# A change to a kernel

A Trainium2 kernel in raw Bass. Each change is traced through the code before it is run; then its result is given, and at the end why.

## The inputs

From the reference program:

~~~python
kernel_name = 'mk_xattn_seq_d1_seqx_r2_5eebc4'
~~~

The reference program's inputs, by name, type and shape:

~~~text
x: float32 [2, 2048, 512]
ctx_768: float32 [2, 77, 384]
mask_BxS2_if1: int32 [2, 77]
L0_xattn_Wq: float32 [512, 4096]
L0_xattn_Wk: float32 [384, 4096]
L0_xattn_Wv: float32 [384, 4096]
L0_xattn_Wo: float32 [4096, 512]
L0_xattn_gamma: float32 [512]
L0_xattn_beta: float32 [512]
~~~

## The kernel

This version passes the check below. Parts that the changes do not touch are left out, as marked.

~~~python
from contextlib import ExitStack
import concourse.bass as bass
from concourse import mybir
F32 = mybir.dt.float32
F32R = mybir.dt.float32r
I32 = mybir.dt.int32
ALU = mybir.AluOpType
ACT = mybir.ActivationFunctionType
AX_X = mybir.AxisListType.X
P = 128
BANK = 512
EPS = 1e-5
DMA_INC = 16
HALF_LOWEST = -3.0e38
PAD_FROM = 96
STRIP = 32
class Shapes:
    def __init__(self, x_tiles, ctx_t, w_proj, w_out, mask):
# ... lines 19 to 23 left out
        self.batches, self.keys = mask.shape
# ... lines 25 to 27 left out
        self.row = self.heads * self.keys
        self.half = self.row // 2
# ... lines 30 to 32 left out
        self.kept_half = self.kept_row // 2
        self.slot = self.keys + self.keys % 2
        self.main = P // self.batches
        self.rest = self.keys - self.main
        self.rest_toks = self.batches * self.rest
        self.rest_rows = self.heads * self.rest
        self.key_t = -(-self.row // P)
        self.per_batch = self.tiles // self.batches
        assert self.toks == self.batches * self.keys and self.half <= BANK and self.heads % 2 == 0
        assert 2 * self.toks <= BANK and self.model <= BANK and self.dim_t == self.model_t == 4
        assert 0 < self.rest_toks <= STRIP and self.rest_rows <= P and self.heads * self.main == (self.key_t - 1) * P
        assert self.batches == 2 and self.kept % 2 == 0 and self.heads // 2 * self.slot <= BANK
def build(nc, x_tiles, x_rows, ctx_t, wk, wq_t, wv, wo, mask, gamma, beta, out, turned):
# ... lines 46 to 52 stand in the diff
    FREE_VW = 3
    FULL_PROJ, FULL_OUT = 3, 2
    RESTS_OF_VECTOR = (USES - 1,)
    STRIPS = P // STRIP
    NPAIRS = T // 2
    A11, A12, A22, S1, S2, S3, S4 = range(7)
# ... lines 59 to 61 left out
    KT = s.model_t // 2
    T_ORDER = (T1, T3, T2, T4)
# ... lines 64 to 67 left out
    with ExitStack() as stack:
        def sb(name, shape, dt=F32):
            return stack.enter_context(nc.sbuf_tensor(name, shape, dt))
        def sem(name):
            return stack.enter_context(nc.semaphore(name))
# ... lines 73 to 87 left out
        with ExitStack() as late:
            def lt(name, shape, dt=F32):
                return late.enter_context(nc.sbuf_tensor(name, shape, dt))
            xo_lo0 = lt("xo_lo0", [P, 7, KT, P], F32R)
            x_sum = lt("x_sum", [P, 4, KT, P])
            xo_hi0 = lt("xo_hi0", [P, 7, KT, P], F32R)
            xo_lo1 = lt("xo_lo1", [P, 7, KT, P], F32R)
# ... lines 95 to 101 stand in the diff
        with ExitStack() as raw:
            w_proj_sb = [raw.enter_context(nc.sbuf_tensor(f"w_proj{n}", [P, s.dim_t, s.ctx_t, P], F32))
                         for n in range(W_RING)]
# ... lines 105 to 116 left out
        def vw_and_proj(name, n):
            with ExitStack() as early:
                early.enter_context(nc.sbuf_tensor(f"vw_first{n}", [P, FREE_VW, s.batches, s.model], F32R))
                w_proj_hi.append(early.enter_context(nc.sbuf_tensor(f"w_proj_hi{n}", [P, s.dim_t, s.ctx_t, P], F32R)))
            with ExitStack() as early:
                early.enter_context(nc.sbuf_tensor(f"vw_taken{n}", [P, FREE_VW, s.batches, s.model], F32R))
# ... lines 123 to 130 left out
        with ExitStack() as spare:
            first_keys = spare.enter_context(nc.sbuf_tensor("first_keys", [P, s.dim_t, s.toks], F32))
# ... lines 133 to 137 left out
        t_hi1 = sb("t_hi1", [P, 3, KT, s.kept_half], F32R)
        sb("gap13", [P, 3 * KT * (s.half - s.kept_half)])
        t_hi, t_lo = [t_hi0, t_hi1], [t_lo0, t_lo1]
# ... lines 141 to 148 stand in the diff
        inv_sums = sb("inv_sums", [P, H])
        stats = sb("stats", [P, 15])
        mean_var = [sb(f"mean_var{n}", [P, 2]) for n in range(2)]
        rstd0 = sb("rstd0", [P, 1])
        with ExitStack() as early:
            def et(name, shape, dt=F32):
                return early.enter_context(nc.sbuf_tensor(name, shape, dt))
# ... lines 156 to 158 left out
            wo_lo_late = et("wo_lo_late", [P, s.model_t, s.dim_t, P], F32R)
            v_rest = [et(f"v_rest{n}", [P, s.dim_t, STRIP]) for n in range(2)]
            ctx_turned = et("ctx_turned", [P, s.ctx_t, s.toks])
# ... lines 162 to 170 stand in the diff
        kv_full = [prob1[:, 0:s.kept_row].rearrange("p (m k) -> p m k", m=s.dim_t),
# ... lines 172 to 178 stand in the diff
        pairs = [stack.enter_context(nc.psum_tensor(f"pair{n}", [P, 2, 512], F32)) for n in range(4)]
        ps_scores = pairs[1::-1]
        bank_a = ps_scores[0][:, 0, :]
        ps_pt = pairs[2]
        pt_blocks = ps_pt[:, :, :].rearrange("p a n -> p (a n)")[:, 0:s.key_t * P]\
# ... lines 184 to 187 left out
        HALF_HEADS = s.heads // 2
        slots = [pair[:, :, 0:HALF_HEADS * s.slot].rearrange("p a (h k) -> p a h k", k=s.slot) for pair in ps_scores]
        (scores_a, scores_e), (kept_a, kept_e) = [[slots[0][:, n, :, 0:keys] for n in range(2)] for keys in (s.keys, s.kept)]
# ... lines 191 to 209 left out
        pe_pt, pe_out = sem("pe_pt"), sem("pe_out")
# ... lines 211 to 214 left out
        act_exp, act_pt_hi = sem("act_exp"), sem("act_pt_hi")
# ... lines 216 to 218 left out
        act_exp_a, act_seed, act_x_in = sem("act_exp_a"), sem("act_seed"), sem("act_x_in")
        dve_mask, dve_ctx_lo, dve_o_lo = sem("dve_mask"), sem("dve_ctx_lo"), sem("dve_o_lo")
        dve_kv_lo, dve_rest = sem("dve_kv_lo"), sem("dve_rest")
        dve_a_lo, dve_vw_lo = sem("dve_a_lo"), sem("dve_vw_lo")
        dve_max, dve_inv, dve_prob = sem("dve_max"), sem("dve_inv"), sem("dve_prob")
        dve_pt_lo, dve_resid, dve_stats, dve_mv = sem("dve_pt_lo"), sem("dve_resid"), sem("dve_stats"), sem("dve_mv")
        pool_eps, dve_t, dve_t_lo = sem("pool_eps"), sem("dve_t"), sem("dve_t_lo")
        dve_comb, dve_half_max = sem("dve_comb"), sem("dve_half_max")
        dve_rel, dve_first_keys, act_last_key = sem("dve_rel"), sem("dve_first_keys"), sem("act_last_key")
        dve_centred, dve_last = sem("dve_centred"), sem("dve_last")
        pool_const, pool_p_lo = sem("pool_const"), sem("pool_p_lo")
        pool_rstd, pool_out = sem("pool_rstd"), sem("pool_out")
        pool_sum, pool_xo_lo = sem("pool_sum"), sem("pool_xo_lo")
# ... lines 232 to 238 stand in the diff
        def apart(p):
            return p < APART
# ... lines 241 to 244 left out
        def keys_put(p):
            return 3 if apart(p) else 4 if batch_of(p) == 0 else 6
# ... lines 247 to 274 left out
        def head_cols(t, half, h):
            rows = t[:, 2 * half:2 * half + 2, :, h * s.kept:(h + 1) * s.kept]
            apart = s.kept_row + (place(h, 1) - h) * s.kept
# ... lines 278 to 282 left out
        def block_of(chunk, tile, half):
            cols = slice(half * KT * P, (half + 1) * KT * P)
            return xt_in[chunk % XT_RING][:, tile, cols].rearrange("p (k q) -> p k q", q=P)
# ... lines 286 to 309 left out
        def mains_of(t):
            return t.rearrange("p (j k) -> p j k", k=2 * s.keys)[:, :, s.rest:s.rest + P]
# ... lines 312 to 327 left out
        def xo_lo_done(p, n):
            return SPLITS * p + n
# ... lines 330 to 352 left out
        def steps_of(n):
            at = T_ORDER.index(n)
# ... lines 355 to 358 left out
        def x_first(i):
            return FIRST_ON_X <= i <= T - 4 and i % 2 == 0
        def x_ahead(i):
            return sum(x_first(j) for j in range(i))
# ... lines 363 to 371 stand in the diff
            return 2 * p // s.per_batch
        def new_batch(p):
            return 2 * p % s.per_batch == 0
# ... lines 375 to 377 left out
        def _(sp):
            xt_v = x_tiles.rearrange("t p k q -> p t (k q)")
            x_v = x_rows.rearrange("(t p) n -> p t n", p=P)
            def load_xt(c):
                if c < XT_RING:
                    sp.wait_ge(dve_first_keys, 2)
# ... lines 384 to 395 left out
            def load_w_proj(u):
                src = (wk, wv)[u // H][u % H]
# ... lines 398 to 407 left out
            def load_w_out(u):
                src = (wq_t, wo)[u // H][u % H]
                if u >= W_RING:
                    sp.wait_ge(pe_outp, 2 * (u - W_RING + 1))
                if u == 0:
                    for half in range(2):
                        sp.dma_start(half_cols(w_out_sb[0], half), half_cols(src, half)).then_inc(ld_third[half], DMA_INC)
                else:
                    sp.dma_start(w_out_sb[u % W_RING][:, :, :, :], src).then_inc(ld_w_out[u % W_RING], DMA_INC)
            def store(t):
                sp.wait_ge(pool_out, t + 1)
                if t == LAST - 1:
                    sp.wait_ge(dve_last, 1)
# ... lines 421 to 440 stand in the diff
                sp.dma_start(rest_rows[place(h, 0) * rest_of:(place(h, 0) + 1) * rest_of, :, :],
                             strip_sb[0:rest_of, :, :]).then_inc(ld_rest, DMA_INC)
                for n in range(2):
                    b = 1 - n
                    to = place(h + n, b) * rest_of
                    sp.dma_start(rest_rows[to:to + rest_of, b, :], strip_sb[rest_of:2 * rest_of, n, :])\
                      .then_inc(ld_rest, DMA_INC)
            sp.dma_start(ctx_sb[:, :, :], ctx_t).then_inc(ld_ctx, DMA_INC)
            load_w_proj(0)
            for u in range(USES):
# ... lines 451 to 457 left out
                if u == H:
                    sp.dma_start(gamma_sb[:, :], gamma.partition_broadcast(P)).then_inc(ld_gamma, DMA_INC)
                    sp.dma_start(beta_sb[:, :], beta.partition_broadcast(P)).then_inc(ld_beta, DMA_INC)
# ... lines 461 to 464 left out
            sp.wait_ge(pe_outp, 2 * USES)
# ... lines 466 to 468 left out
                load_xt(c)
            for p in range(2, NPAIRS):
# ... lines 471 to 482 stand in the diff
                    sp.wait_ge(dve_last, 2)
                    sp.dma_start(out[t * P:(t + 1) * P, 0:COLS], out_sb[t % OUT_RING][:, 0:COLS])\
                      .then_inc(stored[t % OUT_RING], DMA_INC)
                else:
                    store(t)
            for n in range(OUT_RING):
                sp.wait_ge(stored[n], DMA_INC * len(range(n, T, OUT_RING)))
            sp.wait_ge(stored_last, DMA_INC)
        @block.tensor
        def _(pe):
            def open_gaps_of_e():
                pe.wait_ge(dve_prob, T - 1)
# ... lines 495 to 621 left out
            def first_product(p):
# ... lines 623 to 625 left out
                pe.wait_ge(pool_xo_lo, xo_lo_done(p, 1))
                product(p, kept_a, A11, right(a_hi, b, 0, 0), right(a_lo, b, 0, 0), False)
# ... lines 628 to 634 stand in the diff
                    pe.wait_ge(dve_comb, sums_before(p))
                product(p, kept_b, S2, t_at(t_hi, a_hi, T2, b), t_at(t_lo, a_lo, T2, b), apart(p))
            def product_s1(p):
# ... lines 638 to 644 stand in the diff
            def first_products(p):
                first_product(p)
                if apart(p):
# ... lines 648 to 654 left out
                pe.wait_ge(act_a11, p + 1)
                product(p, kept_a, A12, right(a_hi, b, 1, 0), right(a_lo, b, 1, 0), False)
# ... lines 657 to 663 stand in the diff
                product_s4(p)
                product_on_b(p)
            def product_s4(p):
                b = batch_of(p)
                pe.wait_ge(dve_comb, sums_before(p) + (2 if apart(p) else 1))
                product(p, kept_d if apart(p) else kept_e, S4, right(a_hi, b, 1, 1), right(a_lo, b, 1, 1), apart(p))
            def product_on_b(p):
                b = batch_of(p)
                pe.wait_ge(pool_xo_lo, xo_lo_done(p, 4))
                pe.wait_ge(dve_comb, sums_before(p) + (3 if apart(p) else 2))
                product(p, kept_b, A22, t_at(t_hi, a_hi, T4, b), t_at(t_lo, a_lo, T4, b), False)
# ... lines 675 to 681 stand in the diff
                for j in range(s.key_t - 1):
                    pe.transpose(ps_pt[:, j // 4, (j % 4) * P:(j % 4 + 1) * P], mains_of(prob[i % 2][:, :])[:, j, :],
# ... lines 684 to 687 left out
                mm.then_inc(pe_pt, 1)
            def rows_of(j):
                return P if j < s.key_t - 1 else s.rest_rows
            def out_rows(i):
                b = i // s.per_batch
                on_x = x_first(i)
                pe.wait_ge(dve_pt_lo, i + 1)
# ... lines 695 to 757 left out
            for p in range(2, NPAIRS):
# ... lines 759 to 765 left out
                    last_products(p)
                else:
# ... lines 768 to 774 stand in the diff
                    transpose_prob(a - 1)
                out_rows(a - 2)
# ... lines 777 to 783 left out
        def _(act):
            for w, ld, to in ((wk[0], ld_first, w_proj_sb[0]), (wk[1], ld_second, w_proj_sb[1])):
                for m in range(0, s.dim_t, 2):
                    act.dma_start(tile_cols(to, m), tile_cols(w, m)).then_inc(ld[m], DMA_INC)
# ... lines 788 to 805 left out
            def round_kv(u):
                if u >= 2:
                    act.wait_ge(pe_outp, 2 * (u - 1))
                to = first_keys if u == 0 else kv_full[u] if whole_out(u) else kv_split(u)
# ... lines 810 to 838 left out
            def split_rest(b):
                if b == 0:
                    act.wait_ge(ld_rest, strips_moved(H // 2))
                    act.wait_ge(dve_t_lo, len(T_PARTS))
                act.activation(vw_hi[0:s.rest_rows, s.key_t - 1, b, :], rest_rows[0:s.rest_rows, b, :], ACT.Copy)\
                   .then_inc(act_vw_hi, 1)
            def last_keys(p):
                act.wait_ge(dve_mask, 1)
                at = batch_of(p) * s.keys + s.kept
# ... lines 848 to 859 left out
                for heads in places:
                    over = low if len(heads.shape) == 2 else low.unsqueeze(1)
                    act.activation(heads, over.to_broadcast(list(heads.shape)), ACT.Copy, scale=2.0)\
                       .then_inc(act_last_key, 1)
            def seed(p):
                if p == 0:
                    act.wait_ge(dve_t, s.batches * T_STEPS[T4])
                    act.wait_ge(dve_t_lo, t_no[T2, s.batches - 1])
                    act.wait_ge(dve_mask, 1)
                else:
                    act.wait_ge(act_exp_a, p)
                b = batch_of(p)
# ... lines 872 to 893 stand in the diff
            def exps_second(p):
                i = 2 * p + 1
                act.wait_ge(dve_max, i + 1)
                for h in range(H):
                    cols = slice(h * s.keys, (h + 1) * s.keys)
                    src = c2[:, cols] if apart(p) else scores_bd[:, h // HALF_HEADS, h % HALF_HEADS, :]
                    e = act.activation(prob[i % 2][:, cols], src, ACT.Exp,
                                       bias=neg_max[i % 2][:, h:h + 1], accum_out=sums[i % 2][:, h:h + 1])
                e.then_inc(act_exp, 1)
            def round_t(n, b):
                act.wait_ge(dve_t, t_done(n, b))
                act.activation(t_at(t_hi, a_hi, n, b), t_sum(n, b), ACT.Copy).then_inc(act_t_hi, 1)
            def round_blocks(p):
# ... lines 907 to 921 left out
            def round_first_sums(p):
                act.wait_ge(pool_sum, 4 * p + 2)
                act.activation(xo_hi[p % 2][:, S1:S2 + 1, :, :], x_sum[:, 0:2, :, :], ACT.Copy).then_inc(act_xo_hi, 1)
            def round_later_sums(p):
                act.wait_ge(pool_sum, 4 * p + 4)
                act.activation(xo_hi[p % 2][:, S3:S4 + 1, :, :], x_sum[:, 2:4, :, :], ACT.Copy).then_inc(act_xo_hi, 1)
            def copy_a11(p):
                act.wait_ge(pe_prod, PRODUCTS * p + 1)
                if p > APART:
                    act.wait_ge(act_exp, 2 * p)
                elif p == APART:
                    act.wait_ge(dve_comb, sums_before(p))
                elif p > 0:
                    act.wait_ge(dve_comb, sums_before(p - 1) + 1)
                act.activation(kept_heads(s1[:, :]) if apart(p) else kept_b, kept_a, ACT.Copy).then_inc(act_a11, 1)
            def copy_s1(p):
                act.wait_ge(pe_prod, s1_done(p))
# ... lines 939 to 955 stand in the diff
                act.wait_ge(pool_rstd, i + 1)
                act.wait_ge(dve_centred, i + 1)
                act.activation(c, c, ACT.Copy, scale=rstd[i % 2][:, 0:1]).then_inc(act_scaled, 1)
            def scale_first_half(i):
# ... lines 960 to 962 left out
                act.activation(c, c, ACT.Copy, scale=rstd[i % 2][:, 0:1]).then_inc(act_scaled, 1)
            def put_x(i):
                c = i // CHUNK
                act.wait_ge(ld_x[c % X_RING], use(c, X_RING))
                act.wait_ge(dve_centred, i - 1)
                act.activation(ps_out[:, i % 2, 0:s.model], x_in[c % X_RING][:, i % CHUNK, :], ACT.Copy).then_inc(act_x_in, 1)
# ... lines 969 to 1025 left out
            exps_first(1)
            split_rest(1)
            last_keys(2)
# ... lines 1029 to 1069 stand in the diff
            split_pt(T - 1)
            scale(T - 3)
            scale_first_half(T - 2)
            act.wait_ge(dve_last, 3)
            act.dma_start(out[LAST * P:T * P, COLS:s.model], out_sb[LAST % OUT_RING][:, COLS:s.model])\
               .then_inc(stored_last, DMA_INC)
        @block.vector
        def _(dve):
            def relate_ctx():
                dve.wait_ge(ld_ctx, DMA_INC)
                for b in range(s.batches):
                    keys = ctx_sb[:, :, b * s.keys:(b + 1) * s.keys]
# ... lines 1082 to 1089 left out
            def relate_first_keys():
                for half in range(2):
                    tiles = slice(2 * half, 2 * half + 2)
                    keys = by_batch(first_keys[:, tiles, :])
# ... lines 1094 to 1101 left out
            def split_w_out(u, halves=range(2)):
                to = w_out_lo[u % W_RING] if u < H else values_lo(u)
# ... lines 1104 to 1167 left out
            def combine_first(p):
                if apart(p):
                    add_u2(p)
                add_w2(p)
# ... lines 1172 to 1186 left out
            def combine_c22(p):
                dve.wait_ge(pe_prod, s3_done(p))
                if apart(p):
                    dve.wait_ge(dve_comb, sums_before(p) + 2)
                if p > 0:
                    dve.wait_ge(act_exp, 2 * p)
                if apart(p):
                    dve.tensor_tensor(kept_of(c2[:, s.half:s.row]), kept_b, kept_heads(w2), ALU.add).then_inc(dve_comb, 1)
                else:
                    dve.tensor_tensor(kept_d, kept_b, kept_heads(s1[:, :]), ALU.add).then_inc(dve_comb, 1)
# ... lines 1197 to 1200 left out
            def max_c11(p):
                a = 2 * p
                dve.wait_ge(pe_prod, c11_done(p))
                if p > 0:
                    dve.wait_ge(act_exp, a - 1)
                max_of(neg_max[a % 2][:, 0:HALF_HEADS], scores_a).then_inc(dve_half_max, 1)
            def combine_c12(p):
                if apart(p):
                    add_c12(p)
                max_c12(p)
# ... lines 1211 to 1223 left out
            def combine_c21(p):
                if apart(p):
                    add_c21(p)
                max_c2(p)
# ... lines 1228 to 1230 left out
            def max_c2(p):
                a = 2 * p
                to = neg_max[(a + 1) % 2][:, :]
# ... lines 1234 to 1239 left out
                dve.wait_ge(act_last_key, keys_put(p))
                if apart(p):
                    max_of(to, by_keys(c2[:, :])).then_inc(dve_max, 1)
                else:
                    max_of(to.rearrange("p (a h) -> p a h", a=2), scores_bd).then_inc(dve_max, 1)
# ... lines 1245 to 1250 stand in the diff
                dve.wait_ge(dve_inv, i + 1)
                scales = inv.rearrange("p (j n) -> p j n", n=2).unsqueeze(3)
                if i >= 2 and by_transfer(i - 2):
                    dve.wait_ge(dve_turn, turn_no(i - 2) + 1)
                elif i >= 2:
                    dve.wait_ge(pe_pt, pt_no(i - 2) + 1)
                dve.tensor_tensor(prob_rest[i % 2][:, 0:s.rest_rows].rearrange("p (j n k) -> p j n k", n=2, k=s.rest),
                                  ends_of(prob[i % 2][:, :], H // 2), scales.to_broadcast([P, H // 2, 2, s.rest]), ALU.mult)
                mains = mains_of(prob[i % 2][:, :]).rearrange("p j (n k) -> p j n k", n=2)
                dve.tensor_tensor(mains, mains, scales.to_broadcast([P, H // 2, 2, s.main]), ALU.mult)\
# ... lines 1261 to 1277 stand in the diff
                c = i // CHUNK
                dve.wait_ge(pe_out, i + 1)
                dve.wait_ge(ld_x[c % X_RING], use(c, X_RING))
                dve.wait_ge(dve_centred, i)
                y = ps_out[:, i % 2, 0:s.model]
                dve.tensor_tensor(y, ps_out[:, i % 2, 0:s.model], x_in[c % X_RING][:, i % CHUNK, :], ALU.add)\
                   .then_inc(dve_resid, 1)
# ... lines 1285 to 1287 left out
            def moments(i):
                y = ps_out[:, i % 2, 0:s.model]
                if x_first(i):
                    dve.wait_ge(pe_out, i + 1)
                    dve.wait_ge(dve_centred, i)
                else:
                    dve.wait_ge(dve_resid, x_behind(i + 1))
                if i == 0:
                    dve.wait_ge(pool_eps, 1)
                dve.bn_stats(stats[:, 6:12], y).then_inc(dve_stats, 1)
                dve.wait_ge(dve_stats, i + 1)
                aggregate(i, stats[:, 6:15])
# ... lines 1300 to 1303 left out
            def centre(i, y):
                mv = mean_var[i % 2]
                dve.wait_ge(dve_mv, i + 1)
                if i == 0:
                    dve.wait_ge(ld_gamma, DMA_INC)
                    dve.wait_ge(pool_rest, s.batches)
                if i >= 2:
                    dve.wait_ge(pool_out, i - 1)
                dve.scalar_tensor_tensor(out=centred[i % 2][:, :], in0=y, scalar=mv[:, 0:1], in1=gamma_sb[:, :],
                                         op0=ALU.subtract, op1=ALU.mult).then_inc(dve_centred, 1)
# ... lines 1314 to 1390 left out
            combine_first(1)
            max_c11(1)
# ... lines 1393 to 1399 stand in the diff
            split_pt(1)
            residual(0)
            moments(0)
            odd_bank, even_bank = ps_out[:, 1, 0:s.model], ps_out[:, 0, 0:s.model]
            for p in range(2, NPAIRS):
                a = 2 * p
                if p == 2:
# ... lines 1407 to 1415 left out
                    residual(a - 3)
                    moments(a - 3)
# ... lines 1418 to 1452 stand in the diff
            residual(T - 2)
            layer_norm(T - 2)
# ... lines 1455 to 1461 left out
        def _(pool):
# ... lines 1463 to 1470 left out
            def inverse_deviation(i):
                pool.wait_ge(dve_mv, i + 1)
                if i >= 2:
                    pool.wait_ge(act_scaled, i - 1)
                pool.tensor_tensor(rstd[i % 2][:, :], mean_var[i % 2][:, 1:2], minus_half[:, :], ALU.pow).then_inc(pool_rstd, 1)
            def shift(i):
                pool.wait_ge(act_scaled, i + 1)
                if i >= OUT_RING:
                    pool.wait_ge(stored[i % OUT_RING], DMA_INC * (i // OUT_RING))
                pool.tensor_tensor(out_sb[i % OUT_RING][:, :], centred[i % 2][:, :], beta_sb[:, :], ALU.add)\
                    .then_inc(pool_out, 1)
# ... lines 1482 to 1489 left out
            def first_block_sum(p):
                c = p
                a21, a22 = block_of(c, 1, 0), block_of(c, 1, 1)
                pool.wait_ge(ld_xt[c % XT_RING], use(c, XT_RING))
                if p == 0:
                    pool.wait_ge(pe_proj, 2 * (USES - 2))
                else:
                    pool.wait_ge(act_xo_hi, SPLITS * p)
# ... lines 1498 to 1512 stand in the diff
                    pool.wait_ge(pe_prod, PRODUCTS * (p - 1))
                elif p == 1:
# ... lines 1515 to 1518 left out
                src = xt_in[c % XT_RING][:, 0, :].rearrange("p (b k q) -> p b k q", b=2, q=P) if count == 2 \
                    else block_of(c, 1, 1).unsqueeze(1)
                blocks = slice(block, block + count)
                pool.tensor_tensor(xo_lo[p % 2][:, blocks, :, :], src, xo_hi[p % 2][:, blocks, :, :].bitcast(F32),
                                   ALU.subtract).then_inc(pool_xo_lo, 1)
            def split_sums(p, block, rounded):
                pool.wait_ge(act_xo_hi, SPLITS * p + rounded)
                blocks, at = slice(block, block + 2), block - S1
                pool.tensor_tensor(xo_lo[p % 2][:, blocks, :, :], x_sum[:, at:at + 2, :, :],
                                   xo_hi[p % 2][:, blocks, :, :].bitcast(F32), ALU.subtract).then_inc(pool_xo_lo, 1)
            def split_rest(b):
                pool.wait_ge(act_vw_hi, 2 * H + b + 1)
                pool.tensor_tensor(vw_lo[0:s.rest_rows, s.key_t - 1, b, :], rest_rows[0:s.rest_rows, b, :],
                                   vw_hi[0:s.rest_rows, s.key_t - 1, b, :].bitcast(F32), ALU.subtract)\
                    .then_inc(pool_rest, 1)
# ... lines 1534 to 1568 left out
            split_sums(0, S3, 4)
            split_block(0, A22, 1, 2)
# ... lines 1571 to 1594 stand in the diff
                    shift(i)
                elif i < LAST:
                    shift_first_half(i)
def kernel(x, ctx_768, mask_BxS2_if1, L0_xattn_Wq, L0_xattn_Wk, L0_xattn_Wv, L0_xattn_Wo, L0_xattn_gamma,
# ... lines 1599 to 1603 left out
    _, keys, ctx_width = ctx_768.shape
# ... lines 1605 to 1628 left out
    arrays = {name: np.ascontiguousarray(a) for name, a in arrays.items()}
    nc = bacc.Bacc("TRN2", target_bir_lowering=False, num_devices=1, dynamic_dma_scratch_size=1024)
# ... lines 1631 to 1637 stand in the diff
~~~

## The check

Each version is built for the chip and then run in the instruction-level simulator with its race detector on. The run must end, and the outputs must be finite and agree with the reference within bounds. A version can fail by a data race, a semaphore race, a deadlock, NaN or inf, wrong values, a read of memory that it has not written, or a refusal by the build. The simulator fills memory that was never written with NaN and refuses most reads of bytes that still belong to an earlier tile.

## Change 1, to the kernel above

~~~diff
--- before.py
+++ after.py
@@ -46,7 +46,8 @@
     s = Shapes(x_tiles, ctx_t, wk, wo, mask)
     T, H, USES = s.tiles, s.heads, 2 * s.heads
     W_RING, XT_RING, X_RING, OUT_RING = 3, 2, 3, 3
-    FIRST_TURNED, FIRST_ON_X = 3, 2
+    FIRST_TURNED, FIRST_ON_X = (6, 3), 2
+    EVEN_BY_TRANSFER = 4
     CHUNK = 2
     CHUNKS = T // CHUNK
     WARM_UP = 8
@@ -95,7 +96,7 @@
             lt("gap0", [P, 256])
             xo_hi1 = lt("xo_hi1", [P, 7, KT, P], F32R)
             lt("gap1", [P, 256])
-            blocks_t = lt("blocks_t", [P, STRIPS, s.key_t, STRIP])
+            blocks_odd = lt("blocks_odd", [P, STRIPS, s.key_t, STRIP])
             lt("gap3", [P, s.row + P - s.key_t * P])
             x_in = [lt(f"x_in{n}", [P, CHUNK, s.model]) for n in range(X_RING)]
             xo_hi, xo_lo = [xo_hi0, xo_hi1], [xo_lo0, xo_lo1]
@@ -141,8 +142,8 @@
         with ExitStack() as early:
             strip_sb = early.enter_context(nc.sbuf_tensor("strip_sb", [P, 2, s.model], F32))
         c12 = sb("c12", [P, s.half])
-        prob_rest = [sb("prob_rest0", [P, s.rest_rows]), sb("prob_rest1", [P, P])]
-        sb("gap2", [P, 288 - s.rest_rows - P])
+        prob_rest = [sb(f"prob_rest{n}", [P, P]) for n in range(2)]
+        sb("gap2", [P, 288 - 2 * P])
         prob1 = sb("prob1", [P, s.row])
         neg_max = [sb(f"neg_max{n}", [P, H]) for n in range(2)]
         sums = [sb(f"sums{n}", [P, H]) for n in range(2)]
@@ -162,9 +163,11 @@
             rest_rows = et("rest_rows", [P, s.batches, s.model])
             wo_lo_even = et("wo_lo_even", [P, s.model_t, s.dim_t, P], F32R)
             assert s.dim_t * s.model_t * P <= 2 * s.batches * s.model
-        c2 = sb("c2", [P, s.row])
-        u2_w2 = sb("u2_w2", [P, 2, s.kept_half])
-        sb("gap14", [P, 2 * (s.half - s.kept_half)])
+        with ExitStack() as early:
+            c2 = early.enter_context(nc.sbuf_tensor("c2", [P, s.row], F32))
+            u2_w2 = early.enter_context(nc.sbuf_tensor("u2_w2", [P, 2, s.kept_half], F32))
+        blocks_t = [sb("blocks_even", [P, STRIPS, s.key_t, STRIP]), blocks_odd]
+        prob_t_even = sb("prob_t_even", [P, STRIPS, s.key_t, STRIP])
         u2, w2 = u2_w2[:, 0, :], u2_w2[:, 1, :]
         prob = [sb("prob0", [P, s.row]), prob1]
         assert s.dim_t * s.kept_toks == s.kept_row
@@ -172,7 +175,7 @@
                    second_keys[:, :].rearrange("p (m k) -> p m k", m=s.dim_t)]
         pt_hi = [sb(f"pt_hi{n}", [P, s.key_t, P], F32R) for n in range(2)]
         pt_lo = [sb(f"pt_lo{n}", [P, s.key_t, P], F32R) for n in range(2)]
-        prob_t = sb("prob_t", [P, STRIPS, s.key_t, STRIP])
+        prob_t = [prob_t_even, sb("prob_t_odd", [P, STRIPS, s.key_t, STRIP])]
         centred = [sb(f"centred{n}", [P, s.model]) for n in range(2)]
         out_sb = [sb(f"out_sb{n}", [P, s.model]) for n in range(OUT_RING)]
         rstd = [rstd0, sb("rstd1", [P, 1])]
@@ -232,7 +235,8 @@
         pool_o_lo, pool_v_rest, pool_turned = sem("pool_o_lo"), sem("pool_v_rest"), sem("pool_turned")
         pool_rest = sem("pool_rest")
         dve_zero, dve_turn, act_turn = sem("dve_zero"), sem("dve_turn"), sem("act_turn")
-        kept_turn, ld_turn = sem("kept_turn"), sem("ld_turn")
+        kept_turn = [sem(f"kept_turn{n}") for n in range(2)]
+        ld_turn = [sem(f"ld_turn{n}") for n in range(2)]
         LAST = T - 1
         COLS = s.model // 2
         last_ae = ps_scores[0][:, :, 0:COLS]
@@ -363,9 +367,23 @@
         def x_behind(i):
             return i - x_ahead(i)
         def by_transfer(i):
-            return i % 2 == 1 and FIRST_TURNED <= i <= T - 4
+            return FIRST_TURNED[i % 2] <= i <= T - 4
         def turn_no(i):
-            return (i - FIRST_TURNED) // 2
+            return sum(by_transfer(j) for j in range(i))
+        def same_side_no(i):
+            return (i - FIRST_TURNED[i % 2]) // 2
+        def out_of_banks(i):
+            return by_transfer(i) and i % 2 == 1
+        def taken_no(i):
+            return sum(by_transfer(j) and not out_of_banks(j) for j in range(i))
+        def by_strips(t):
+            return t[:, :, :].rearrange("p t (a q) -> p t a q", q=STRIP)
+        def landed(i):
+            return prob_t[i % 2][:, :, :, :].rearrange("p a t q -> p t a q")
+        def bank_free(i):
+            return i - 1 if out_of_banks(i - 1) else i
+        def a22_early(p):
+            return p >= EVEN_BY_TRANSFER
         def pt_no(i):
             return sum(not by_transfer(j) for j in range(i))
         def batch_of(p):
@@ -421,20 +439,25 @@
                 sp.dma_start(out[t * P:(t + 1) * P, :], out_sb[t % OUT_RING][:, :])\
                   .then_inc(stored[t % OUT_RING], DMA_INC)
             def keep_blocks(i):
+                side = i % 2
                 sp.wait_ge(dve_turn, turn_no(i) + 1)
-                if i > FIRST_TURNED:
-                    sp.wait_ge(ld_turn, STRIPS * DMA_INC * turn_no(i))
-                sp.dma_start(turned.rearrange("g a j f -> (a j) g f"),
-                             blocks_t[:, :, :, :].rearrange("p g t q -> p g (t q)")).then_inc(kept_turn, DMA_INC)
+                if i > FIRST_TURNED[side]:
+                    sp.wait_ge(ld_turn[side], STRIPS * DMA_INC * same_side_no(i))
+                sp.dma_start(turned[side].rearrange("g a j f -> (a j) g f"),
+                             blocks_t[side][:, :, :, :].rearrange("p g t q -> p g (t q)"))\
+                  .then_inc(kept_turn[side], DMA_INC)
             def load_turned(i):
-                sp.wait_ge(kept_turn, DMA_INC * (turn_no(i) + 1))
-                if i == FIRST_TURNED:
+                side = i % 2
+                sp.wait_ge(kept_turn[side], DMA_INC * (same_side_no(i) + 1))
+                if i == FIRST_TURNED[side]:
                     sp.wait_ge(pool_rest, s.batches)
-                else:
-                    sp.wait_ge(act_turn, turn_no(i))
+                elif out_of_banks(i):
+                    sp.wait_ge(dve_pt_lo, i - 1)
+                else:
+                    sp.wait_ge(act_turn, taken_no(i - 2) + 1)
                 for g in range(STRIPS):
-                    sp.dma_start(prob_t[g * STRIP:(g + 1) * STRIP, :, :, :].rearrange("p a t q -> p a (t q)"),
-                                 turned[g].rearrange("a j f -> j a f")).then_inc(ld_turn, DMA_INC)
+                    sp.dma_start(prob_t[side][g * STRIP:(g + 1) * STRIP, :, :, :].rearrange("p a t q -> p a (t q)"),
+                                 turned[side, g].rearrange("a j f -> j a f")).then_inc(ld_turn[side], DMA_INC)
             def move_strips(pair):
                 h, rest_of = 2 * pair, s.rest
                 sp.wait_ge(act_strip, pair + 1)
@@ -471,12 +494,14 @@
                 a = 2 * p
                 if p + 2 < CHUNKS:
                     load_xt(p + 2)
-                if by_transfer(a - 1):
-                    keep_blocks(a - 1)
-                    load_turned(a - 1)
+                moved = [i for i in (a - 1, a) if by_transfer(i)]
+                for i in moved:
+                    keep_blocks(i)
+                for i in moved:
+                    load_turned(i)
+                store(a - 4)
                 if X_RING <= p + 1 < CHUNKS:
                     load_x(p + 1)
-                store(a - 4)
                 store(a - 3)
             for t in range(T - 4, T):
                 if t == LAST:
@@ -628,7 +653,7 @@
             def product_s2(p):
                 b = batch_of(p)
                 pe.wait_ge(act_xo_hi, SPLITS * p + 3)
-                pe.wait_ge(pool_xo_lo, xo_lo_done(p, 2))
+                pe.wait_ge(pool_xo_lo, xo_lo_done(p, 3 if a22_early(p) else 2))
                 if not apart(p):
                     pe.wait_ge(act_a11, p + 1)
                 elif p > 0:
@@ -638,7 +663,7 @@
                 b = batch_of(p)
                 if not apart(p):
                     pe.wait_ge(act_xo_hi, SPLITS * p + 3)
-                    pe.wait_ge(pool_xo_lo, xo_lo_done(p, 2))
+                    pe.wait_ge(pool_xo_lo, xo_lo_done(p, 3 if a22_early(p) else 2))
                     pe.wait_ge(dve_prob, 2 * p - 1)
                     pe.wait_ge(act_last_key, keys_put(p))
                 product(p, kept_d if apart(p) else kept_e, S1, t_at(t_hi, a_hi, T1, b), t_at(t_lo, a_lo, T1, b))
@@ -657,7 +682,7 @@
             def product_s3(p):
                 b = batch_of(p)
                 pe.wait_ge(act_xo_hi, SPLITS * p + 4)
-                pe.wait_ge(pool_xo_lo, xo_lo_done(p, 3))
+                pe.wait_ge(pool_xo_lo, xo_lo_done(p, 4 if a22_early(p) else 3))
                 pe.wait_ge(dve_comb, sums_before(p) + 1)
                 product(p, kept_b, S3, t_at(t_hi, a_hi, T3, b), t_at(t_lo, a_lo, T3, b), apart(p))
             def last_products(p):
@@ -675,7 +700,7 @@
             def transpose_prob(i):
                 pe.wait_ge(dve_prob, i + 1)
                 if i >= 1:
-                    pe.wait_ge(dve_pt_lo, i)
+                    pe.wait_ge(dve_pt_lo, bank_free(i))
                 else:
                     pe.wait_ge(dve_vw_lo, 2 * H)
                     pe.wait_ge(act_strip, H // 2)
@@ -768,7 +793,8 @@
                     product_on_a(p)
                     product_s3(p)
                     product_s4(p)
-                    transpose_prob(a - 2)
+                    if not by_transfer(a - 2):
+                        transpose_prob(a - 2)
                     product_on_b(p)
                     out_rows(a - 3)
                 if p == NPAIRS - 1:
@@ -872,22 +898,28 @@
                 low = mask_low[:, b * s.keys:(b + 1) * s.keys].unsqueeze(1).to_broadcast([P, HALF_HEADS, s.keys])
                 act.activation(scores_a, low, ACT.Copy, scale=2.0).then_inc(act_seed, 1)
             def exps_first(p):
+                exps_of_a(p)
+                if p + 1 < NPAIRS:
+                    seed(p + 1)
+                if p == 0:
+                    last_keys(0)
+                    round_later_sums(1)
+                elif p == 2:
+                    round_later_sums(p + 1)
+                exps_of_e(p)
+            def exps_of_a(p):
                 i = 2 * p
                 act.wait_ge(dve_half_max, p + 1)
-                for h in range(H):
-                    if h == H // 2:
-                        e.then_inc(act_exp_a, 1)
-                        if p + 1 < NPAIRS:
-                            seed(p + 1)
-                        if p == 0:
-                            last_keys(0)
-                            round_later_sums(1)
-                        elif 2 <= p < NPAIRS - 1:
-                            round_later_sums(p + 1)
-                        act.wait_ge(dve_max, i + 1)
+                for h in range(HALF_HEADS):
+                    e = act.activation(prob[i % 2][:, h * s.keys:(h + 1) * s.keys], scores_a[:, h, :], ACT.Exp,
+                                       bias=neg_max[i % 2][:, h:h + 1], accum_out=sums[i % 2][:, h:h + 1])
+                e.then_inc(act_exp_a, 1)
+            def exps_of_e(p):
+                i = 2 * p
+                act.wait_ge(dve_max, i + 1)
+                for h in range(HALF_HEADS, H):
                     at = h % HALF_HEADS * s.keys
-                    src = scores_a[:, h, :] if h < HALF_HEADS else c12[:, at:at + s.keys] if apart(p) \
-                        else scores_e[:, h - HALF_HEADS, :]
+                    src = c12[:, at:at + s.keys] if apart(p) else scores_e[:, h - HALF_HEADS, :]
                     e = act.activation(prob[i % 2][:, h * s.keys:(h + 1) * s.keys], src, ACT.Exp,
                                        bias=neg_max[i % 2][:, h:h + 1], accum_out=sums[i % 2][:, h:h + 1])
                 e.then_inc(act_exp, 1)
@@ -939,17 +971,21 @@
                 act.wait_ge(dve_comb, sums_before(p))
                 act.activation(kept_heads(s1[:, :]), kept_e, ACT.Copy).then_inc(act_s1, 1)
             def take_turned(i):
-                act.wait_ge(ld_turn, STRIPS * DMA_INC * (turn_no(i) + 1))
-                act.wait_ge(dve_pt_lo, i)
-                src = prob_t[:, :, :, :].rearrange("p a t q -> p t a q")
-                act.activation(pt_blocks.rearrange("p t (a q) -> p t a q", q=STRIP), src, ACT.Copy).then_inc(act_turn, 1)
+                act.wait_ge(ld_turn[i % 2], STRIPS * DMA_INC * (same_side_no(i) + 1))
+                act.wait_ge(dve_pt_lo, bank_free(i))
+                act.activation(pt_blocks.rearrange("p t (a q) -> p t a q", q=STRIP), landed(i), ACT.Copy)\
+                   .then_inc(act_turn, 1)
             def split_pt(i):
-                if by_transfer(i):
-                    act.wait_ge(act_turn, turn_no(i) + 1)
-                else:
-                    act.wait_ge(pe_pt, pt_no(i) + 1)
                 if i >= 2:
                     act.wait_ge(pe_out, i - 1)
+                if out_of_banks(i):
+                    act.wait_ge(ld_turn[i % 2], STRIPS * DMA_INC * (same_side_no(i) + 1))
+                    act.activation(by_strips(pt_hi[i % 2]), landed(i), ACT.Copy).then_inc(act_pt_hi, 1)
+                    return
+                if by_transfer(i):
+                    act.wait_ge(act_turn, taken_no(i) + 1)
+                else:
+                    act.wait_ge(pe_pt, pt_no(i) + 1)
                 act.activation(pt_hi[i % 2][:, :, :], pt_blocks, ACT.Copy).then_inc(act_pt_hi, 1)
             def scale(i):
                 c = centred[i % 2][:, :]
@@ -1029,41 +1065,42 @@
             copy_a11(2)
             split_pt(1)
             exps_second(1)
-            for p in range(2, NPAIRS):
+            copy_s1(2)
+            split_pt(2)
+            put_x(2)
+            round_blocks(3)
+            scale(0)
+            round_first_sums(3)
+            exps_first(2)
+            exps_second(2)
+            for p in range(3, NPAIRS):
                 a = 2 * p
-                if p > 2:
-                    copy_a11(p)
+                copy_a11(p)
                 copy_s1(p)
-                if p > 2:
+                if p == 3:
                     scale(a - 5)
-                if by_transfer(a - 3):
-                    take_turned(a - 3)
-                    split_pt(a - 3)
-                if p == 2:
-                    split_pt(a - 2)
-                    put_x(a - 2)
                 if p + 1 < NPAIRS:
                     round_blocks(p + 1)
+                split_pt(a - 3)
                 if p == 3:
+                    split_pt(a - 2)
+                put_x(a - 2)
+                exps_of_a(p)
+                if by_transfer(a - 2):
+                    take_turned(a - 2)
+                    split_pt(a - 2)
+                exps_of_e(p)
+                scale(a - 4)
+                if p + 1 < NPAIRS:
                     round_first_sums(p + 1)
-                    split_pt(a - 2)
-                    scale(a - 4)
-                    put_x(a - 2)
-                else:
-                    scale(a - 4)
-                    if p + 1 < NPAIRS:
-                        round_first_sums(p + 1)
-                if p > 3:
-                    put_x(a - 2)
-                    split_pt(a - 2)
-                exps_first(p)
-                if p == NPAIRS - 1:
+                    seed(p + 1)
+                    round_later_sums(p + 1)
+                else:
                     split_pt(a - 1)
                 exps_second(p)
-                if p > 2 and p + 1 == NPAIRS:
-                    scale(a - 3)
                 if p + 1 < NPAIRS and new_batch(p + 1):
                     last_keys(p + 1)
+                scale(a - 3)
             split_pt(T - 2)
             last_x()
             scale(T - 4)
@@ -1245,6 +1282,8 @@
             def normalise(i):
                 inv = beyond_e if inverse_on_e(i) else beyond_d
                 dve.wait_ge(act_exp, i + 1)
+                if i % s.per_batch == s.per_batch - 1 and i < LAST:
+                    dve.wait_ge(act_last_key, keys_put((i + 1) // 2))
                 if i > 0:
                     dve.wait_ge(dve_prob, i)
                 dve.reciprocal(inv, sums[i % 2][:, :]).then_inc(dve_inv, 1)
@@ -1261,17 +1300,21 @@
                    .then_inc(dve_prob, 1)
             def turn_blocks(i):
                 dve.wait_ge(dve_prob, i + 1)
-                if i == FIRST_TURNED:
-                    dve.wait_ge(dve_zero, 1)
-                else:
-                    dve.wait_ge(kept_turn, DMA_INC * turn_no(i))
-                to = blocks_t[:, :, :, :].rearrange("p g t q -> p t g q")
-                main = mains_of(prob[1][:, :]).rearrange("p t (g k) -> p t g k", k=STRIP)
+                if i == FIRST_TURNED[i % 2]:
+                    dve.wait_ge(dve_zero, 2)
+                else:
+                    dve.wait_ge(kept_turn[i % 2], DMA_INC * same_side_no(i))
+                to = blocks_t[i % 2][:, :, :, :].rearrange("p g t q -> p t g q")
+                main = mains_of(prob[i % 2][:, :]).rearrange("p t (g k) -> p t g k", k=STRIP)
                 dve.transpose(to[:, 0:s.key_t - 1, :, :], main)
-                dve.transpose(to[:, s.key_t - 1, :, :], prob_rest[1][:, :].rearrange("p (g k) -> p g k", k=STRIP))\
+                dve.transpose(to[:, s.key_t - 1, :, :], prob_rest[i % 2][:, :].rearrange("p (g k) -> p g k", k=STRIP))\
                    .then_inc(dve_turn, 1)
             def split_pt(i):
                 dve.wait_ge(act_pt_hi, i + 1)
+                if out_of_banks(i):
+                    dve.tensor_tensor(by_strips(pt_lo[i % 2]), landed(i), by_strips(pt_hi[i % 2]).bitcast(F32),
+                                      ALU.subtract).then_inc(dve_pt_lo, 1)
+                    return
                 dve.tensor_tensor(pt_lo[i % 2][:, :, :], pt_blocks, pt_hi[i % 2][:, :, :].bitcast(F32),
                                   ALU.subtract).then_inc(dve_pt_lo, 1)
             def residual(i):
@@ -1393,7 +1436,8 @@
             combine_c22(1)
             split_pt(0)
             normalise(1)
-            dve.memset(prob_rest[1][:, s.rest_rows:P], 0.0).then_inc(dve_zero, 1)
+            for n in range(2):
+                dve.memset(prob_rest[n][:, s.rest_rows:P], 0.0).then_inc(dve_zero, 1)
             combine_c12(1)
             combine_c21(1)
             normalise(2)
@@ -1418,35 +1462,48 @@
                     centre(a - 3, odd_bank)
                     normalise(a)
                     continue
+                if p == 3:
+                    combine_first(p)
+                    moments(a - 4)
+                    split_pt(a - 3)
+                    max_c11(p)
+                    combine_c22(p)
+                    centre(a - 4, even_bank)
+                    normalise(a - 1)
+                    turn_blocks(a - 1)
+                    split_pt(a - 2)
+                    combine_c12(p)
+                    combine_c21(p)
+                    normalise(a)
+                    turn_blocks(a)
+                    residual(a - 3)
+                    moments(a - 3)
+                    centre(a - 3, odd_bank)
+                    continue
+                moments(a - 4)
+                normalise(a - 1)
                 combine_first(p)
-                if p == 3:
-                    moments(a - 4)
-                split_pt(a - 3)
+                centre(a - 4, even_bank)
                 max_c11(p)
                 combine_c22(p)
-                if p == 3:
-                    centre(a - 4, even_bank)
-                normalise(a - 1)
+                split_pt(a - 3)
+                combine_c12(p)
                 if by_transfer(a - 1):
                     turn_blocks(a - 1)
+                combine_c21(p)
                 split_pt(a - 2)
-                combine_c12(p)
-                combine_c21(p)
-                if p == NPAIRS - 1:
-                    normalise(a)
+                normalise(a)
+                if by_transfer(a):
+                    turn_blocks(a)
                 residual(a - 3)
                 if p == NPAIRS - 1:
                     split_pt(a - 1)
                 moments(a - 3)
                 centre(a - 3, odd_bank)
-                if p == NPAIRS - 1:
-                    normalise(a + 1)
-                    moments(a - 2)
-                    split_pt(a)
-                else:
-                    normalise(a)
-                    moments(a - 2)
-                centre(a - 2, even_bank)
+            normalise(T - 1)
+            moments(T - 4)
+            split_pt(T - 2)
+            centre(T - 4, even_bank)
             residual(T - 3)
             layer_norm(T - 3)
             split_pt(T - 1)
@@ -1498,15 +1555,16 @@
                     pool.wait_ge(pool_xo_lo, xo_lo_done(p, 0))
                 pool.tensor_tensor(x_sum[:, 0, :, :], a21, a22, ALU.add).then_inc(pool_sum, 1)
             def later_block_sums(p):
-                c = p
-                a11, a12 = block_of(c, 0, 0), block_of(c, 0, 1)
-                a21 = block_of(c, 1, 0)
-                sum1, sum2, sum3, sum4 = [x_sum[:, n, :, :] for n in range(4)]
+                second_block_sum(p)
+                last_block_sums(p)
+            def second_block_sum(p):
                 pool.wait_ge(pool_sum, 4 * p + 1)
-                pool.tensor_tensor(sum2, sum1, a11, ALU.subtract).then_inc(pool_sum, 1)
-                pool.tensor_tensor(sum3, a11, a21, ALU.subtract).then_inc(pool_sum, 1)
+                pool.tensor_tensor(x_sum[:, 1, :, :], x_sum[:, 0, :, :], block_of(p, 0, 0), ALU.subtract).then_inc(pool_sum, 1)
+            def last_block_sums(p):
+                a11, a12, a21 = block_of(p, 0, 0), block_of(p, 0, 1), block_of(p, 1, 0)
+                pool.tensor_tensor(x_sum[:, 2, :, :], a11, a21, ALU.subtract).then_inc(pool_sum, 1)
                 pool.wait_ge(pool_sum, 4 * p + 2)
-                pool.tensor_tensor(sum4, a12, sum2, ALU.subtract).then_inc(pool_sum, 1)
+                pool.tensor_tensor(x_sum[:, 3, :, :], a12, x_sum[:, 1, :, :], ALU.subtract).then_inc(pool_sum, 1)
             def split_block(p, block, count, rounded):
                 c = p
                 if p >= 2:
@@ -1571,24 +1629,38 @@
             pool.wait_ge(ld_beta, DMA_INC)
             for p in range(NPAIRS):
                 a = 2 * p
-                if a >= 4:
-                    inverse_deviation(a - 4)
-                if p + 1 < NPAIRS:
+                if p + 1 < EVEN_BY_TRANSFER:
+                    if a >= 4:
+                        inverse_deviation(a - 4)
                     block_sums(p + 1)
                     if p == 1:
                         split_rest(0)
                     split_block(p + 1, A11, 2, 1)
                     split_sums(p + 1, S1, 3)
                     split_sums(p + 1, S3, 4)
-                if a >= 4:
-                    shift(a - 4)
-                    inverse_deviation(a - 3)
+                    if a >= 4:
+                        shift(a - 4)
+                        inverse_deviation(a - 3)
+                    split_block(p + 1, A22, 1, 2)
+                    if p == 1:
+                        split_rest(1)
+                    if a >= 4:
+                        shift(a - 3)
+                    continue
                 if p + 1 < NPAIRS:
+                    split_block(p + 1, A11, 2, 1)
+                    first_block_sum(p + 1)
+                    second_block_sum(p + 1)
                     split_block(p + 1, A22, 1, 2)
-                if p == 1:
-                    split_rest(1)
-                if a >= 4:
-                    shift(a - 3)
+                inverse_deviation(a - 4)
+                if p + 1 < NPAIRS:
+                    last_block_sums(p + 1)
+                    split_sums(p + 1, S1, 3)
+                shift(a - 4)
+                inverse_deviation(a - 3)
+                if p + 1 < NPAIRS:
+                    split_sums(p + 1, S3, 4)
+                shift(a - 3)
             for i in range(T - 4, T):
                 inverse_deviation(i)
                 if i < LAST - 1:
@@ -1631,7 +1703,7 @@
     aps = {n: nc.dram_tensor(n, a.shape, mybir.dt.from_np(a.dtype), kind="ExternalInput").ap()
            for n, a in arrays.items()}
     out = nc.dram_tensor("out", (batches * queries, model), F32, kind="ExternalOutput").ap()
-    turned = nc.dram_tensor("turned", (4, 4, 32, 160), F32, kind="Internal").ap()
+    turned = nc.dram_tensor("turned", (2, 4, 4, 32, 160), F32, kind="Internal").ap()
     build(nc, out=out, turned=turned, **aps)
     result = run_bass_kernel_spmd(nc, [arrays], core_ids=[0])
     return result.results[0]["out"].reshape(batches, queries, model)
~~~

### Trace

1. The diff, in order.
- Constants: `FIRST_TURNED = (6, 3)`, `EVEN_BY_TRANSFER = 4`.
- `blocks_t` and `prob_t` become one buffer per parity; the even pair lies over `c2` and `u2_w2`. `prob_rest[0]` widens to 128.
- `kept_turn`, `ld_turn` and DRAM `turned` become one per side.
- SP: both keeps, then both loads; `store(a - 4)` precedes `load_x`.
- PE: `pool_xo_lo` counts move for p >= 4; even transposes become conditional.
- ACT: `exps_first` is split and the loop reordered; odd `split_pt` reads `prob_t` directly.
- DVE: a new wait in `normalise`, two memsets, a new order.
- Pool: a new order of splits and sums for p >= 4.

2. Sizes. The literal shape gives key_t*32 = 160, so key_t = 5. The width of T is in no printed line; T = 32 (2 * 2048 rows of `x` in tiles of 128), NPAIRS = 16, 8 heads, 77 keys and 76 kept are taken as working values. Then `c2` is 616 and `u2_w2` 608 floats, plus gap 8 = 1232. The new pair is 640 + 640 = 1280. Later tensors move by 48 floats, 192 bytes; the total cannot be formed. `prob_rest` plus gap stays 288.

3. Does `blocks_even` or `prob_t_even` overwrite live `c2` or `u2_w2`? They serve only `apart(p)` pairs. The first write is `turn_blocks(6)`, at DVE p = 3, after `normalise(6)` waited `act_exp` 7. ACT's earlier `exps_second` reads are behind that count, and so are the u2/w2 sums, which come on DVE before the `dve_max` that `exps_second` waited for. `load_turned(6)` waits `kept_turn[0]`, which follows `dve_turn`. Closed if APART <= 3; `copy_a11` orders p == APART at this early stage.

4. Does the 48-float shift expose `rest_rows`? `load_turned` for both first tiles waits `pool_rest`, and `centre(0)` waits it too. The sizes of lines 156 to 158 are left out, so no overlap is shown.

5. Transfers. Odd: 3, 5, ..., 27. Even: 6, 8, ..., 28. `turn_no`: 3→0, 5→1, 6→2, 7→3, 8→4, 12→8. DVE turns 5 then 6 at p = 3, 7 then 8 at p = 4, 11 then 12 at p = 6, none at p = 15. `dve_turn` counts agree. `dve_zero` reaches 2 from two memsets; both first turns wait 2, so columns 104 to 127 of each `prob_rest` are written.

6. DMA counts. `keep_blocks(5)` waits `ld_turn[1]` 64, `keep_blocks(7)` 128; each load adds four times 16. The Trainium skill's DMA page says only the full count means the data landed; each wait asks for the full sum. `load_turned(5)` waits `dve_pt_lo` 4, so `split_pt(3)` has read `prob_t[1]`, the ACT read lying behind `act_pt_hi`. `load_turned(8)` waits `act_turn` taken_no(6)+1 = 1, set by `take_turned(6)`. `turn_blocks(8)` waits `kept_turn[0]` 16.

7. Is the PSUM transpose pair still guarded? `take_turned(6)` waits `bank_free(6)` = 5, so `split_pt(4)`, the last reader, is done. `transpose_prob(4)` waits 3, since tile 3 skips the banks. `transpose_prob(29)` waits 29, after `split_pt(28)`. `pe_pt`: transposes 0,1,2,4, then 29; pt_no(29) = 4, wait 5.

8. `prob[0]` reuse. `exps_of_a(3)` writes tile 6 over tile 4. ACT runs `split_pt(4)` first, which waits `pe_pt`. `exps_of_a(4)` waits `dve_half_max` 5, from `max_c11(4)`, behind `turn_blocks(6)` on the in-order DVE. `exps_second(15)` comes after `split_pt(29)`. Closed.

9. Operands. `landed(i)` is [128, 5, 4, 32], three free dims; `by_strips` has the same shape. ACT and DVE read SBUF and write SBUF F32R, as the normalise operands show three free dims are accepted.

10. Pool, p = 3: `split_block(4, A11)` → `pool_xo_lo` 17, A22 → 18, S1 → 19, S3 → 20. PE: S2 and S1 wait 19, S3 waits 20, A22 waits 20. A12 rides with A11. `x_sum[0]` is overwritten only after `act_xo_hi` 16 and `pool_xo_lo` 16; the sum splits wait ACT's roundings 3 and 4. Split A11 now reads `xt_in` before Pool's own `ld_xt` wait, but it waits on ACT's rounding of the same chunk; round_blocks' waits are left out.

11. Does Pool deadlock with ACT? Pool: `inverse_deviation(2)` needs `moments(2)`, early in DVE p = 3. ACT: `scale(2)`, `round_first_sums(4)` needing `pool_sum` 18, `seed(4)`, `round_later_sums(4)` needing 20. Pool then does S1, `shift(2)`, `inverse_deviation(3)` needing `moments(3)`, which needs `out_rows(3)` from PE p = 3, whose counts are the old ones. Then S3 and `shift(3)`, with `scale(3)` closing ACT p = 3. No cycle. p = 4 repeats it: `put_x(6)` needs `dve_centred` 5, and `centre(4)` precedes `max_c11(4)`.

12. Does SP's order hold anything up? At p = 3, `load_turned(5)` follows `keep_blocks(6)`, which needs `exps_of_e(3)`. ACT needs tile 5 only at p = 4. `take_turned(12)` at p = 7 follows SP p = 6. `load_x(5)` waits behind `store(4)`, but chunk 5 is used two iterations on.

13. `normalise(15)` moved ahead of `combine_first(8)`. Its reciprocal goes to a PSUM bank where `last_keys(8)` may write. The new line waits `act_last_key` keys_put(8) = 6, issued at the end of ACT p = 7 after `exps_second(7)`. Lines 848 to 859 could hold a further wait; none is printed. Even tiles: `product_s1(p)` waits `dve_prob` 2p-1 as before.

14. Tail. DVE p = 15: moments 26, 27, then `normalise(31)`, `moments(28)`, `split_pt(30)`, `centre(28)`, residual and norm of 29. `dve_stats`, `dve_prob` and `dve_pt_lo` rise in tile order. ACT's scale order is 0 to 29 without a skip, and Pool's tail loop starts at 28.

15. Weighing. No fault follows from the printed lines. The riskiest new access is DVE's reciprocal in `normalise(15)` beside ACT's `last_keys(8)` in one bank, closed by `dve.wait_ge(act_last_key, keys_put((i + 1) // 2))`. What remains is the overlay shift and the left-out waits. The forecast is a pass.

Verdict before the run: it passes the check (chance of passing: 72 in 100).

### Result

The version passed the check.

## Why change 1 passed

A near version failed with a data race:

~~~text
PsumBankConflict: PSUM bank conflict (core 0): DVE WRITE(pair0) and the earlier Activation WRITE(pair0) both use PSUM bank 1, partitions 0-31, and nothing orders them: the earlier instruction is Activation instruction #361 and engine DVE is only synchronized with Activation instructions through #359.
Prior Instruction I-3663 : ACT Activation out=[dt.float32@pair0_set+76:[[1024, 128], [512, 2], [78, 4]]] in=[dt.float32@mask_low_set+153:[[154, 128], [0, 2], [0, 4]], 0, 2, 0] func=ActivationFunctionType.Copy  update:S[act_last_key]++1
[cut]
~~~

From that version to this one:

~~~diff
--- before.py
+++ after.py
@@ -1283,4 +1283,6 @@
                 inv = beyond_e if inverse_on_e(i) else beyond_d
                 dve.wait_ge(act_exp, i + 1)
+                if i % s.per_batch == s.per_batch - 1 and i < LAST:
+                    dve.wait_ge(act_last_key, keys_put((i + 1) // 2))
                 if i > 0:
                     dve.wait_ge(dve_prob, i)
~~~

The easiest place to break was `normalise(15)`. For pairs from 4 on, the change puts `normalise(a - 1)` ahead of `combine_first(p)`. Its `dve.reciprocal(inv, ...)` writes `beyond_e` or `beyond_d`, while ACT's `last_keys(8)` fills key column 76 after `exps_second(7)`. The wait on `act_exp` 16 covers only the exponentials. The added `dve.wait_ge(act_last_key, keys_put((i + 1) // 2))`, met at i = 15 with count 6, covers the key writes.

The near version lacks only that wait. Its message names an ACT Copy into `pair0` at offset 76 from `mask_low` offset 153 = 77 + 76, so batch 1, updating `act_last_key`. DVE was synchronised through #359, the write is #361. The DVE instruction is cut from the message; it is likely this reciprocal.

Before the change, `combine_c22(p)` came before `normalise(a - 1)`. It waits for `s3_done(p)`, and PE reaches S3 after `product_s1` has waited `act_last_key`, so the order was carried through PE.

The rule is in the message and in the Trainium skill's PSUM page: two engines on one bank and quadrant must be ordered, even at different addresses. The chip itself was not run.

The trace in hindsight. The forecast was right. Step 13 decided it: it found the moved `normalise(15)`, the count 6 and the line that closes it, though it left the shared bank at "may write", which the near message makes concrete. Step 2 took T = 32 and the head and key counts as working values; the message's strides 154, 78 and count 4 bear out 77 keys and 8 heads. Step 3 assumed the value of APART, step 4 the neighbours of `rest_rows`, step 10 the waits in `round_blocks`; all rest on left-out lines. Step 11's "p = 4 repeats it" was not traced, and DVE there begins with `moments(4)` and `normalise(7)`. The pass settles these doubts for the simulator only.

To carry over. When a vector step is moved ahead of one that waited on PE, list which ACT reads and writes of the same PSUM bank were ordered only through that PE wait, and look for a direct wait that replaces it.
